# A change to a kernel

A Trainium2 kernel in raw Bass. Each change is traced through the code before it is run; then its result is given, and at the end why.

## The inputs

From the reference program:

~~~python
kernel_name = 'mk_adj_resnorm_d2_adj_r2_5be5c9'
~~~

The reference program's inputs, by name, type and shape:

~~~text
x: float32 [16, 512, 384]
adj: float32 [16, 512, 512]
L0_gnn_Wq: float32 [384, 384]
L0_gnn_bq: float32 [384]
L0_gnn_Wk: float32 [384, 384]
L0_gnn_bk: float32 [384]
L0_gnn_Wv: float32 [384, 384]
L0_gnn_bv: float32 [384]
L0_gnn_beta: float32 []
L1_gnn_W_left: float32 [2, 384, 384]
L1_gnn_W_right: float32 [2, 384, 384]
L1_gnn_W_lin: float32 [2, 384, 384]
L1_gnn_b_lin: float32 [2, 384]
L1_gnn_ln_a: float32 [2, 384]
L1_gnn_ln_b: float32 [2, 384]
~~~

## The kernel

This version passes the check below. Parts that the changes do not touch are left out, as marked.

~~~python
from contextlib import ExitStack
import concourse.bass as bass
from concourse import mybir
from concourse.alu_op_type import AluOpType as ALU
F32 = mybir.dt.float32
F32R = mybir.dt.float32r
ACT = mybir.ActivationFunctionType
NB, N, D, H = 16, 512, 384, 12
HD = D // H
P = 128
NT = N // P
DC = D // P
HG = P // HD
NEG = 9.0e15
BIG = 3.0e38
def wait(eng, sem, value):
    if isinstance(value, int) and value <= 0:
        return
    eng.wait_ge(sem, value)
def settle(eng, i, passed):
    if not isinstance(i, int):
        eng.sem_inc(passed, 1)
class Shared:
    def __init__(self, nc, ctx):
        def sb(name, shape, dt=F32):
            return ctx.enter_context(nc.sbuf_tensor(name, shape, dt))
        def sem(name):
            return ctx.enter_context(nc.semaphore(name))
        self.weights = [sb(f"weights{n}", [P, 2, DC, D], F32R) for n in range(3)]
        self.ident = sb("ident", [P, P])
        self.x_raw = sb("x_raw", [P, NT * D])
        self.y = sb("y", [P, NT, D])
        self.aT0 = sb("aT0", [P, NT, N])
        self.up0 = [sb(f"up0_{t}", [P, N - t * P]) for t in range(NT)]
        self.tri_low = sb("tri_low", [P, P])
        self.tri_up = sb("tri_up", [P, P])
        self.pick_low = sb("pick_low", [P, P], mybir.dt.uint32)
        self.diag_t = sb("diag_t", [P, P])
        with ExitStack() as early:
            def over(name, shape, dt=F32):
                return early.enter_context(nc.sbuf_tensor(name, shape, dt))
            stages = [over(f"w_stage{n}", [P, DC, D]) for n in range(2)]
            over("beside_stages", [P, 2 * DC * (N - D)])
            self.bias0 = over("bias0", [P, NT, N])
            self.q_part = [over(f"q_part{s}", [P, N], F32R) for s in range(2)]
            self.k_part = [over(f"k_part{s}", [P, N], F32R) for s in range(2)]
            self.v0 = over("v_sb0", [P, NT, D])
            self.bias_t = over("bias_t", [P, N])
        self.xs = sb("xs", [P, 2, DC, N], F32R)
        self.m_left = sb("m_left", [P, 2, DC, N], F32R)
        self.m_right = sb("m_right", [P, 2, DC, N], F32R)
# ... lines 52 to 54 left out
        self.p_done, self.p_hi, self.p_lo = sem("p_done"), sem("p_hi"), sem("p_lo")
        self.xin_loaded, self.a_loaded0, self.diag_step = sem("xin_loaded"), sem("a_loaded0"), sem("diag_step")
        self.masks_ready, self.x1_stored = sem("masks_ready"), sem("x1_stored")
def build_diagonal(nc, pool, shared, aT, up, t, done):
    wait(pool, shared.diag_step, done)
    nc.gpsimd.tensor_tensor(shared.diag_t[:, :], aT[:, t, t * P:(t + 1) * P], shared.tri_low[:, :],
                            ALU.mult).then_inc(shared.diag_step, 1)
    nc.gpsimd.tensor_tensor(up[t][:, 0:P], up[t][:, 0:P], shared.tri_up[:, :],
                            ALU.mult).then_inc(shared.diag_step, 1)
    wait(pool, shared.diag_step, done + 2)
    nc.gpsimd.tensor_tensor(up[t][:, 0:P], up[t][:, 0:P], shared.diag_t[:, :],
                            ALU.add).then_inc(shared.diag_step, 1)
def make_identity(nc, pool, ident, sem):
    pool.memset(ident[:, :], 0.0).then_inc(sem, 1)
    pool.wait_ge(sem, 1)
    pool.affine_select(out=ident[:, :], in_=ident[:, :], compare_op=ALU.not_equal, fill=1.0, base=0,
                       pattern=[[-1, P]], channel_multiplier=1).then_inc(sem, 1)
def phase_a(nc, shared, x, xT, adj, Wq, bq, Wk, bk, Wv, bv, beta, first_weights, adjT, x1_dram):
    SLOTS = 6
    SUBS = HG * NT
    TILES = SLOTS * SUBS
    RING = 8
    ITERS = NB // 2
    PASSES = ((0, 0), (0, 1), (1, 0))
    SCALE = -1.0 / float(HD) ** 0.5
    PE_Q, PE_K, PE_O = (3, 4, 6), (7, 8, 10), 10
    PE_V_EVEN, PE_V_ODD = (0, 0, 1), (13, 14, 15)
    ACT_Q, ACT_O, ACT_K, ACT_X = 7, 7, 11, (11, 12, 13)
    DVE_V_EVEN, DVE_INVERT, DVE_Q, DVE_O, DVE_K = 4, 4, 8, 10, 13
    DVE_MOMENTS = (7, 9, 13, 15)
    ACT_WEIGHTS, PE_FEATURES, ACT_FEATURES, DVE_FEATURES = (8, 10, 12), (3, 7, 11), (5, 9, 13), (6, 10, 14)
    with ExitStack() as ctx:
        def sb(name, shape, dt=F32):
            return ctx.enter_context(nc.sbuf_tensor(name, shape, dt))
        def ps(name, shape):
            return ctx.enter_context(nc.psum_tensor(name, shape, F32))
        def sem(name):
            return ctx.enter_context(nc.semaphore(name))
# ... lines 93 to 123 left out
        ps_w = [ps(f"ps_w{r}", [P, N]) for r in range(2)]
# ... lines 125 to 142 left out
        def groups(i, k):
            return i * SLOTS + k
        def graphs(i, k):
            return i * 2 + k // 3
        def tiles(i, k, t):
            return i * TILES + k * SUBS + t
        def before(i, k):
            return (i, k - 1) if k else (i - 1, SLOTS - 1)
        def is_first(i, k):
            return isinstance(i, int) and i == 0 and k == 0
        def has_group(i, k, ahead):
            return not (isinstance(i, int) and i * SLOTS + k + ahead >= NB * 3)
        def has_graph(i, k, ahead):
            return not (isinstance(i, int) and i * 2 + k // 3 + ahead >= NB)
        def in_last(i):
            return isinstance(i, int) and i == ITERS - 1
        def tile_before(i, k, t):
            return (i, k, t - HG) if t >= HG else (*before(i, k), t + SUBS - HG)
        def run(eng, body):
            body(0)
            with eng.Fori(1, ITERS - 1) as i:
                body(i)
            body(ITERS - 1)
        block = ctx.enter_context(nc.Block())
        STACK_DMAS = 3 * HG * 16
        @block.sync
        def _(sp):
            def settle_sp(value):
                settle(sp, value, passed_sp)
            def load_xT(b):
                sp.dma_start(xT_f[:, :, :], xT[b].rearrange("(c p) n -> p c n", p=P)).then_inc(xT_loaded, 16)
            def load_adj(b, u):
                sp.dma_start(bias[u][:, :, :], adj[b].rearrange("(t p) n -> p t n", p=P)).then_inc(adj_loaded[u], 16)
            def load_x(b):
                sp.dma_start(x_nat[:, :, :], x[b].rearrange("(t p) d -> p t d", p=P)).then_inc(xn_loaded, 16)
            def store_x1(b):
                wait(sp, x1_ready, b + 1)
                settle_sp(b + 1)
                sp.dma_start(x1_dram[b].rearrange("(t p) d -> p t d", p=P), y[:, :, :]).then_inc(x1_stored, 16)
# ... lines 182 to 197 left out
            def load_phase_b():
                sp.wait_ge(k_done, NB * 3)
                sp.wait_ge(pv_done, (NB - 1) * 3 * NT)
                for n, src in enumerate(first_weights):
                    sp.dma_start(shared.stages[n], src.rearrange("(c p) o -> p c o", p=P)).then_inc(w_staged[n], 16)
                sp.wait_ge(x_lo, NB * DC)
                sp.wait_ge(x1_stored, (NB - 2) * 16)
                sp.dma_start(shared.x_raw[:, :].rearrange("p (t d) -> p t d", d=D),
                             x1_dram[0].rearrange("(t p) d -> p t d", p=P)).then_inc(shared.xin_loaded, 16)
                sp.dma_start(shared.aT0[:, :, :], adjT[0].rearrange("(t p) n -> p t n", p=P)).then_inc(shared.a_loaded0, 16)
                for t in range(NT):
                    sp.dma_start(shared.up0[t][:, :], adj[0][t * P:(t + 1) * P, t * P:N]).then_inc(shared.a_loaded0, 16)
# ... lines 210 to 247 left out
        def _(pe):
            def project_qk(i, k, ahead, w, out, part):
                c = (k + ahead) % 3
                s, t = PASSES[part]
                for h in range(DC):
                    last = nc.tensor.matmul(out[:, :], w[:, s, h, c * P:(c + 1) * P], xTs[:, t, h, :],
                                            start=(part == 0 and h == 0), stop=(part == 2 and h == DC - 1))
                return last
            def project_v(n, part):
                s, t = PASSES[part]
                for h in range(DC):
                    last = nc.tensor.matmul(ps_w[1 - n % 2][:, 0:D], xTs[:, s, h, n * P:(n + 1) * P],
                                            wv[:, t, h, :], start=(part == 0 and h == 0),
                                            stop=(part == 2 and h == DC - 1))
                if part == 2:
                    last.then_inc(v_done, 1)
            def scores(i, k, t):
                n, j = divmod(t, HG)
                if t == 0:
                    wait(pe, q_stacked, (groups(i, k) + 1) * STACK_DMAS)
                    wait(pe, k_stacked, (groups(i, k) + 1) * STACK_DMAS)
                wait(pe, masked, tiles(i, k, t) - 2)
                nc.tensor.matmul(ps_s[(k * SUBS + t) % 3][:, :], q_stack[k % 3][:, j, n * P:(n + 1) * P],
                                 k_stack[k % 3][:, j, :], start=True, stop=True).then_inc(s_done, 1)
            def transpose_p(i, k, t):
                wait(pe, exp_done, tiles(i, k, t) + 1)
                wait(pe, pt_odd if t % 2 else pt_even, i * (TILES // 2) + k * (SUBS // 2) + t // 2)
                for m in range(NT):
                    last = nc.tensor.transpose(ps_t[t % 2][:, m * P:(m + 1) * P],
                                               sm[:, t % RING, m * P:(m + 1) * P], ident[:, :])
                last.then_inc(t_done, 1)
# ... lines 279 to 292 left out
            def transpose_o(i, k):
                wait(pe, o_out, groups(i, k) + 1)
                for n in range(NT):
                    last = nc.tensor.transpose(ps_w[0][:, n * P:(n + 1) * P], oT[:, n * P:(n + 1) * P],
                                               ident[:, :])
                last.then_inc(ot_done, 1)
# ... lines 299 to 344 left out
            def features(c):
                if c == 0:
                    pe.wait_ge(shared.xin_loaded, 16)
                    pe.wait_ge(k_lo, NB * 3)
                else:
                    pe.wait_ge(shared.p_lo, c)
                for n in range(NT):
                    last = nc.tensor.transpose(ps_w[1][:, n * P:(n + 1) * P],
                                               shared.x_raw[:, n * D + c * P:n * D + (c + 1) * P], ident[:, :])
                last.then_inc(shared.p_done, 1)
            def side(r):
                m, c = divmod(r - DC, DC)
                if c == 0:
                    pe.wait_ge(shared.w_split[m], 4)
                if r == DC + 1:
                    pe.wait_ge(normed, NB * 3)
                pe.wait_ge(shared.p_lo, max(DC, r - 1))
                n_mm = 0
                for s, t in ((0, 0), (1, 0), (0, 1)):
                    for h in range(DC):
                        n_mm += 1
                        last = nc.tensor.matmul(ps_w[r % 2][:, :], shared.weights[m][:, s, h, c * P:(c + 1) * P],
                                                xTs[:, t, h, :], start=(n_mm == 1), stop=(n_mm == 9))
                last.then_inc(shared.p_done, 1)
            def weights_split(done, part):
                pe.wait_ge(done, 2 if part == 2 else 1)
            def first_qk(n):
                for part in range(3):
# ... lines 373 to 387 left out
            for n in range(NT):
                pe.wait_ge((k_lo, q_lo, v_out, v_out)[n], max(1, n - 1))
                for part in range(3):
                    project_v(n, part)
            pe.wait_ge(v_out, 4)
            first_qk(1)
            def body(i):
                for k in range(SLOTS):
                    for t in range(SUBS):
                        scores(i, k, t)
                        if t >= HG or not is_first(i, k):
                            transpose_p(*tile_before(i, k, t))
                        share(i, k, t)
                        if in_last(i) and k == SLOTS - 1 and t in PE_FEATURES:
                            features(PE_FEATURES.index(t))
# ... lines 403 to 413 left out
        def _(act):
            def split_x(b, c):
                if c == 0:
                    wait(act, xT_loaded, b * 16 + 16)
                nc.scalar.copy(xTs[:, 0, c, :], xT_f[:, c, :]).then_inc(x_hi, 1)
            def part_hi(i, k, ahead, src, done, col, part, stacked, out):
                c = (k + ahead) % 3
                n = groups(i, k) + ahead
                wait(act, done, n + 1)
                wait(act, stacked, n * STACK_DMAS)
                nc.scalar.activation(part[0][:, :], src[:, :], ACT.Identity, bias=col[:, c:c + 1]).then_inc(out, 1)
            def exps(i, k, t):
                n, j = divmod(t, HG)
                wait(act, masked, tiles(i, k, t) + 1)
                tile = sm[:, t % RING, :]
                nc.scalar.activation(tile, tile, ACT.Exp, bias=least[:, t % RING:t % RING + 1], scale=-1.0,
                                     accum_out=sums[k % 2][:, n, j:j + 1]).then_inc(exp_done, 1)
            def copy_pT(i, k, t):
                n, j = divmod(t, HG)
                wait(act, t_done, tiles(i, k, t) + 1)
                wait(act, pv_done, groups(i, k) * NT + n - 1)
                nc.scalar.copy(pT[n % 2][:, j, :, :],
                               ps_t[1][:, :].rearrange("p (m q) -> p m q", m=NT)).then_inc(pt_odd, 1)
            def copy_o(i, k):
                wait(act, pv_done, (groups(i, k) + 1) * NT)
                wait(act, ot_done, groups(i, k))
                nc.scalar.copy(oT[:, :], ps_o[:, :]).then_inc(o_out, 1)
            def weights_hi(n, w, stage, scale, done, nth=0):
                wait(act, w_staged[n], 16 + nth * 16)
                nc.scalar.activation(w[:, 0, :, :], stage, ACT.Copy, scale=scale).then_inc(done, 1)
            def features_hi(c):
                act.wait_ge(shared.p_done, c + 1)
                if c == 0:
                    act.wait_ge(wq_split, 4)
                    act.wait_ge(wk_split, 4)
                nc.scalar.copy(xTs[:, 0, c, :], ps_w[1][:, :]).then_inc(shared.p_hi, 1)
            def side_hi(r):
                m, c = divmod(r - DC, DC)
                act.wait_ge(shared.p_done, r + 1)
                nc.scalar.copy((shared.m_left, shared.m_right)[m][:, 0, c, :], ps_w[r % 2][:, :]).then_inc(shared.p_hi, 1)
            for c in range(DC):
                split_x(0, c)
# ... lines 456 to 496 left out
        def _(dve):
            def weights_lo(w, stage, scale, done):
                wait(dve, done, 1)
                nc.vector.scalar_tensor_tensor(w[:, 1, :, :], stage, scale, w[:, 0, :, :].bitcast(F32),
                                               ALU.mult, ALU.subtract).then_inc(done, 1)
            def part_lo(i, k, ahead, src, hi, col, part, stacked, out):
                c = (k + ahead) % 3
                n = groups(i, k) + ahead
                wait(dve, hi, n + 1)
                wait(dve, stacked, n * STACK_DMAS)
                nc.vector.scalar_tensor_tensor(part[1][:, :], src[:, :], col[:, c:c + 1], part[0][:, :].bitcast(F32),
                                               ALU.add, ALU.subtract).then_inc(out, 1)
            def mask(i, k, t):
                wait(dve, s_done, tiles(i, k, t) + 1)
                wait(dve, t_done, tiles(i, k, t) - RING + 1)
                if k % 3 == 0 and t == 0:
                    wait(dve, bias_step, (graphs(i, k) + 1) * 3 * NT)
                settle(dve, i, passed_dve)
                nc.vector.tensor_tensor_reduce(out=sm[:, t % RING, :], in0=ps_s[(k * SUBS + t) % 3][:, :],
                                               in1=bias[k // 3][:, t // HG, :],
                                               scale=1.0, scalar=BIG, op0=ALU.add, op1=ALU.min,
                                               accum_out=least[:, t % RING:t % RING + 1]).then_inc(masked, 1)
            def copy_pT(i, k, t):
                n, j = divmod(t, HG)
                wait(dve, t_done, tiles(i, k, t) + 1)
                wait(dve, pv_done, groups(i, k) * NT + n - 1)
                nc.vector.tensor_copy(pT[n % 2][:, j, :, :],
                                      ps_t[0][:, :].rearrange("p (m q) -> p m q", m=NT)).then_inc(pt_even, 1)
            def invert(i, k):
                wait(dve, exp_done, tiles(i, k, SUBS))
                wait(dve, normed, groups(i, k))
                nc.vector.reciprocal(rinv[:, :, :], sums[k % 2][:, :, :]).then_inc(rinv_done, 1)
            def normalise(i, k):
                g = k % 3
                wait(dve, ot_done, groups(i, k) + 1)
                wait(dve, rinv_done, groups(i, k) + 1)
                if g == 0:
                    wait(dve, y_ready, graphs(i, k))
                nc.vector.tensor_tensor(
                    att[:, :, g * P:(g + 1) * P].rearrange("p n (j d) -> p n j d", j=HG),
                    ps_w[0][:, :].rearrange("p (n j d) -> p n j d", n=NT, j=HG),
                    rinv[:, :, :].unsqueeze(3).to_broadcast([P, NT, HG, HD]), ALU.mult).then_inc(normed, 1)
            def values(b, u, n):
                wait(dve, v_done, b * NT + n + 1)
                nc.vector.tensor_tensor(v_sb[u][:, n, :], ps_w[1 - n % 2][:, 0:D], bv_row[:, :],
                                        ALU.add).then_inc(v_out, 1)
            def moments(b, n):
                if n == 0:
                    wait(dve, y_ready, b + 1)
                nc.vector.bn_stats(stats[:, n, :], y[:, n, :]).then_inc(bn_done, 1)
            def mean_var(b):
                wait(dve, bn_done, (b + 1) * NT)
                settle(dve, b, passed_dve)
                for n in range(NT):
                    last = nc.vector.bn_aggr(mv[:, n, :], stats[:, n, :])
                last.then_inc(mv_done, 1)
            def first_bias(n):
                if n == 0:
                    dve.wait_ge(adj_loaded[0], 16)
                    dve.wait_ge(consts, 3)
                wait(dve, bias_step, 3 * n)
                nc.vector.tensor_scalar(bias_t[:, :], bias[0][:, n, :], 0.0, NEG, ALU.is_le,
                                        ALU.mult).then_inc(bias_step, 1)
                dve.wait_ge(bias_step, 3 * n + 1)
                nc.vector.tensor_scalar(bias[0][:, n, :], bias[0][:, n, :], beta_neg[:, 0:1], None,
                                        ALU.mult).then_inc(bias_step, 1)
                dve.wait_ge(bias_step, 3 * n + 2)
                nc.vector.tensor_tensor(bias[0][:, n, :], bias[0][:, n, :], bias_t[:, :],
                                        ALU.add).then_inc(bias_step, 1)
            def features_lo(c):
                dve.wait_ge(shared.p_hi, c + 1)
                nc.vector.tensor_tensor(xTs[:, 1, c, :], ps_w[1][:, :], xTs[:, 0, c, :].bitcast(F32),
                                        ALU.subtract).then_inc(shared.p_lo, 1)
            def side_lo(r):
                m, c = divmod(r - DC, DC)
                dve.wait_ge(shared.p_hi, r + 1)
                to = (shared.m_left, shared.m_right)[m]
                nc.vector.tensor_tensor(to[:, 1, c, :], ps_w[r % 2][:, :], to[:, 0, c, :].bitcast(F32),
                                        ALU.subtract).then_inc(shared.p_lo, 1)
            def finish_last(step):
                b = NB - 1
                if step == 0:
                    wait(dve, normed, NB * 3)
                    wait(dve, xn_loaded, NB * 16)
                    wait(dve, x1_stored, b * 16)
                    nc.vector.tensor_tensor(y[:, :, :], att[:, :, :], x_nat[:, :, :], ALU.add).then_inc(y_ready, 1)
                    for n in range(NT):
                        moments(b, n)
# ... lines 585 to 648 left out
        def _(pool):
            def build_bias(b, u, pair):
                wait(pool, adj_loaded[u], pair * 16 + 16)
                for n in range(NT):
# ... lines 653 to 662 left out
                    nc.gpsimd.tensor_tensor(bias[u][:, n, :], bias[u][:, n, :], bias_t[:, :],
                                            ALU.add).then_inc(bias_step, 1)
            def residual(b):
                wait(pool, normed, b * 3 + 3)
                wait(pool, xn_loaded, b * 16 + 16)
                wait(pool, x1_stored, b * 16)
                nc.gpsimd.tensor_tensor(y[:, :, :], att[:, :, :], x_nat[:, :, :], ALU.add).then_inc(y_ready, 1)
            def inverse_std(b):
                wait(pool, mv_done, b + 1)
                settle(pool, b, passed_pool)
                nc.gpsimd.tensor_scalar(var_e[:, :], mv[:, :, 1], 1e-5, None, ALU.add).then_inc(var_done, 1)
                wait(pool, var_done, b + 1)
                nc.gpsimd.tensor_tensor(rstd[:, :], var_e[:, :], half_neg[:, :], ALU.pow).then_inc(rstd_done, 1)
            def layernorm(b):
                wait(pool, rstd_done, b + 1)
                settle(pool, b, passed_pool)
                for n in range(NT):
                    last = nc.gpsimd.tensor_scalar(y[:, n, :], y[:, n, :], mv[:, n, 0:1], rstd[:, n:n + 1],
                                                   ALU.subtract, ALU.mult)
                last.then_inc(x1_ready, 1)
            def split_x(b):
                for c in range(DC):
                    wait(pool, x_hi, b * DC + c + 1)
                    nc.gpsimd.tensor_tensor(xTs[:, 1, c, :], xT_f[:, c, :], xTs[:, 0, c, :].bitcast(F32),
                                            ALU.subtract).then_inc(x_lo, 1)
            def weights_lo(n):
                w = shared.weights[n]
                pool.wait_ge(shared.w_split[n], 3)
                nc.gpsimd.tensor_tensor(w[:, 1, :, :], shared.stages[n], w[:, 0, :, :].bitcast(F32),
                                        ALU.subtract).then_inc(shared.w_split[n], 1)
# ... lines 693 to 721 left out
            nc.gpsimd.tensor_scalar(tri_up[:, :], tri_low[:, :], -1.0, 1.0, ALU.mult, ALU.add)
            nc.gpsimd.tensor_copy(shared.pick_low[:, :], tri_low[:, :]).then_inc(masks_ready, 1)
            pool.wait_ge(masks_ready, 3)
            pool.wait_ge(shared.a_loaded0, (NT + 1) * 16)
# ... lines 726 to 728 left out
def phase_b(nc, shared, x1_dram, adj, adjT, WT_left, WT_right, WT_lin, b_lin, ln_a, ln_b, ln_a0, ln_b0, out):
    SLOTS = 4
    ITERS = NB // 2
    OUTS = 3 * DC + NT
    HW = D + 2
    EPS_LN, EPS_SUM = 1e-3, 1e-10
    PASSES = ((0, 0), (0, 1), (1, 0))
    with ExitStack() as ctx:
        def sb(name, shape, dt=F32):
            return ctx.enter_context(nc.sbuf_tensor(name, shape, dt))
        def ps(name, shape):
            return ctx.enter_context(nc.psum_tensor(name, shape, F32))
        def sem(name):
            return ctx.enter_context(nc.semaphore(name))
# ... lines 743 to 746 left out
        a_col, b_col = sb("a_col", [P, DC]), sb("b_col", [P, DC])
        a_row, lb_row = sb("a_row", [P, D]), sb("lb_row", [P, D])
        identb, pick_low = shared.ident, shared.pick_low
        half = sb("half", [P, NT])
        half_negb = sb("half_negb", [P, NT])
        aT = [shared.aT0, sb("aT1", [P, NT, N])]
        up = [shared.up0, [sb(f"up1_{t}", [P, N - t * P]) for t in range(NT)]]
        x_in = shared.x_raw[:, :].rearrange("p (t d) -> p t d", d=D)
        x_res = shared.y
        z = sb("z", [P, NT, D])
        hT = [shared.xs, sb("hT1", [P, 2, DC, N], F32R)]
        h_f = [sb(f"h_f{r}", [P, N]) for r in range(2)]
        m_left, m_right = shared.m_left, shared.m_right
        vals = sb("vals", [P, 2, NT, HW], F32R)
        e_row = [sb(f"e_row{r}", [P, N]) for r in range(3)]
        e_diag = sb("e_diag", [P, P])
        e_part = sb("e_part", [P, 2, NT, N], F32R)
        row_sum = sb("row_sum", [P, NT])
        stats, mv = sb("statsb", [P, NT, 6]), sb("mvb", [P, NT, 2])
        var_c, std, den, dens, fac = (sb("var_c", [P, NT]), sb("std", [P, NT]), sb("den", [P, NT]),
                                      sb("dens", [P, NT]), sb("fac", [P, NT]))
        stats2, mv2, var2, rstd2 = (sb("stats2", [P, NT, 6]), sb("mv2", [P, NT, 2]), sb("var2", [P, NT]),
                                    sb("rstd2", [P, NT]))
        ps_p = [ps(f"ps_p{r}", [P, N]) for r in range(2)]
        ps_u = [ps(f"ps_u{r}", [P, N]) for r in range(4)]
        ps_c = [ps(f"ps_c{r}", [P, N]) for r in range(2)]
        rows_loaded, constb = sem("rows_loaded"), sem("constb")
        w1_staged, w1_split = [sem(f"w1_staged{n}") for n in range(3)], [sem(f"w1_split{n}") for n in range(3)]
        passed_dve, passed_pool, passed_sp = sem("passedb_dve"), sem("passedb_pool"), sem("passedb_sp")
        xin_loaded, xres_loaded, a_loaded = (shared.xin_loaded, sem("xres_loaded"),
                                             [shared.a_loaded0, sem("a_loaded1")])
        diag_step = shared.diag_step
        p_done, p_hi, p_full, p_lo = shared.p_done, shared.p_hi, sem("p_full"), shared.p_lo
        u_done, u_read, u_ready, u_exp = sem("u_done"), sem("u_read"), sem("u_ready"), sem("u_exp")
        e_ready, e_hi, e_lo = sem("e_ready"), sem("e_hi"), sem("e_lo")
        c_done, c_read, c_stats, c_mv = sem("c_done"), sem("c_read"), sem("c_stats"), sem("c_mv")
        f_step, den_ready, f_ready, z_ready = sem("f_step"), sem("den_ready"), sem("f_ready"), sem("z_ready")
        affine_a, affine_done, res_done = sem("affine_a"), sem("affine_done"), sem("res_done")
        r_stats, r_mv, r_var, r_rstd = sem("r_stats"), sem("r_mv"), sem("r_var"), sem("r_rstd")
        out_ready, out_stored = sem("out_ready"), sem("out_stored")
        def slots(i, k):
            return i * SLOTS + k
        def is_first(i, k):
            return isinstance(i, int) and i == 0 and k == 0
        def is_last(i, k):
            return isinstance(i, int) and i == ITERS - 1 and k == SLOTS - 1
        def before(i, k):
            return (i, k - 1) if k else (i - 1, SLOTS - 1)
        def after(i, k):
            return (i, k + 1) if k < SLOTS - 1 else (i + 1, 0)
        def finals(i, k):
            return i * 2 + k - 2
        def bank(k, r):
            return (k * OUTS + r) % 2
        def feature_bank(k, c):
            return ps_p[bank(k, c)] if c < 2 else ps_c[0]
        def run(eng, body):
            body(0)
            with eng.Fori(1, ITERS - 1) as i:
                body(i)
            body(ITERS - 1)
        VAL = 3 * DC
        LAYER1 = ((w_left[1], WT_left[1], z[:, 0:DC, :]), (w_right[1], WT_right[1], x_res[:, 0:DC, :]),
                  (w_lin[1], WT_lin[1], aT[1][:, 0:DC, 0:D]))
        DIAG_STEPS = 3 * NT
        ROW_FEATURES = 1
        block = ctx.enter_context(nc.Block())
        @block.sync
        def _(sp):
            def settle_sp(value):
                settle(sp, value, passed_sp)
            def load_adj(b, u):
                sp.dma_start(aT[u][:, :, :], adjT[b].rearrange("(t p) n -> p t n", p=P)).then_inc(a_loaded[u], 16)
                for t in range(NT):
                    sp.dma_start(up[u][t][:, :], adj[b][t * P:(t + 1) * P, t * P:N]).then_inc(a_loaded[u], 16)
            def load_x(b):
                sp.dma_start(x_in[:, :, :], x1_dram[b].rearrange("(t p) d -> p t d", p=P)).then_inc(xin_loaded, 16)
            def load_res(b):
                sp.dma_start(x_res[:, :, :], x1_dram[b].rearrange("(t p) d -> p t d", p=P)).then_inc(xres_loaded, 16)
            def store_out(b):
                wait(sp, out_ready, b + 1)
                settle_sp(b + 1)
                sp.dma_start(out[b].rearrange("(t p) d -> p t d", p=P), x_res[:, :, :]).then_inc(out_stored, 16)
                wait(sp, out_stored, b * 16 + 16)
                settle_sp(b * 16 + 16)
            sp.wait_ge(shared.x1_stored, NB * 16)
            sp.wait_ge(p_done, DC)
            load_x(1)
            for n, (w, src, stage) in enumerate(LAYER1):
                sp.dma_start(stage, src.rearrange("(c p) o -> p c o", p=P)).then_inc(w1_staged[n], 16)
            for dst, src in ((a_col, ln_a0), (b_col, ln_b0)):
                sp.dma_start(dst[:, :], src).then_inc(rows_loaded, 16)
            for dst, src in ((b_row[0], b_lin[0]), (b_row[1], b_lin[1]), (a_row, ln_a[1]), (lb_row, ln_b[1])):
                sp.dma_start(dst[:, :], src.partition_broadcast(P)).then_inc(rows_loaded, 16)
            sp.wait_ge(w1_split[2], 2)
            load_adj(1, 1)
            sp.wait_ge(w1_split[1], 2)
            load_res(0)
            def body(i):
                for k in range(SLOTS):
                    last_iter = isinstance(i, int) and i == ITERS - 1
                    if k in (0, 3) and not (k == 3 and last_iter) and not is_first(i, k):
                        b = i * 2 + (1 if k == 0 else 2)
                        wait(sp, p_done, slots(i, 0) * OUTS + DC if k == 0 else slots(i, 1) * OUTS + DC)
                        settle_sp(slots(i, 0) * OUTS + DC if k == 0 else slots(i, 1) * OUTS + DC)
                        load_x(b)
                    if k == 3 and not last_iter:
                        wait(sp, e_ready, slots(i, 3) * NT)
                        settle_sp(slots(i, 3) * NT)
                        load_adj(i * 2 + 2, 0)
                    if k == 0 and not (isinstance(i, int) and i == 0):
                        wait(sp, e_ready, slots(i, 0) * NT)
                        settle_sp(slots(i, 0) * NT)
                        load_adj(i * 2 + 1, 1)
                        store_out(i * 2 - 2)
                        load_res(i * 2 - 1)
                    if k == 1 and not (isinstance(i, int) and i == 0):
                        store_out(i * 2 - 1)
                        load_res(i * 2)
            run(sp, body)
            store_out(NB - 2)
            load_res(NB - 1)
            store_out(NB - 1)
        @block.tensor
        def _(pe):
            def features(i, k, c):
# ... lines 873 to 877 left out
                if c < 2:
                    wait(pe, p_lo, slots(i, k) * OUTS + c - 1)
                else:
                    wait(pe, c_read, (slots(i, k) - 2) * NT + 3)
                for n in range(NT):
                    last = nc.tensor.transpose(feature_bank(k, c)[:, n * P:(n + 1) * P],
                                               src[:, n, c * P:(c + 1) * P], identb[:, :])
                last.then_inc(p_done, 1)
            def sides(i, k):
                l = k // 2
                wait(pe, p_hi, slots(i, k) * OUTS + DC)
                for m, w in enumerate((w_left[l], w_right[l])):
                    if isinstance(i, int) and i == 0 and k == 2:
                        pe.wait_ge(w1_split[m], 2)
                    for c in range(DC):
                        r = DC + m * DC + c
                        wait(pe, p_lo, slots(i, k) * OUTS + r - 1)
                        n_mm = 0
                        for s, t in ((0, 0), (1, 0), (0, 1)):
                            if t == 1 and r == DC:
                                wait(pe, p_lo, slots(i, k) * OUTS + DC)
                            for h in range(DC):
                                n_mm += 1
                                last = nc.tensor.matmul(ps_p[bank(k, r)][:, :], w[:, s, h, c * P:(c + 1) * P],
                                                        hT[k % 2][:, t, h, :], start=(n_mm == 1), stop=(n_mm == 9))
                        last.then_inc(p_done, 1)
            def values(i, k):
                l = k // 2
                if isinstance(i, int) and i == 0 and k == 2:
                    pe.wait_ge(w1_split[2], 2)
                for n in range(NT):
                    r = VAL + n
                    wait(pe, p_lo, slots(i, k) * OUTS + r - 1)
                    n_mm = 0
                    for s, t in PASSES:
                        for h in range(DC):
                            n_mm += 1
                            last = nc.tensor.matmul(ps_p[bank(k, r)][:, 0:D], hT[k % 2][:, s, h, n * P:(n + 1) * P],
                                                    w_lin[l][:, t, h, :], start=(n_mm == 1), stop=(n_mm == 9))
                    last.then_inc(p_done, 1)
            def scores(i, k, t):
                wait(pe, u_read, slots(i, k) * NT + t - 1)
                if t == 0:
                    wait(pe, p_lo, slots(i, k) * OUTS + 3 * DC)
                for side, (m, lo, hi) in enumerate(((m_left, 0, max(2, t + 1) * P),
                                                    (m_right, min(t, NT - 2) * P, N))):
                    n_mm = 0
                    for s, q in PASSES:
                        for h in range(DC):
                            n_mm += 1
                            last = nc.tensor.matmul(ps_u[(2 * t + side) % 4][:, lo:hi],
                                                    m[:, s, h, t * P:(t + 1) * P], hT[k % 2][:, q, h, lo:hi],
                                                    start=(n_mm == 1), stop=(n_mm == 9))
                last.then_inc(u_done, 1)
            def context(i, k):
                wait(pe, e_lo, slots(i, k) * NT + NT)
                wait(pe, p_lo, slots(i, k) * OUTS + OUTS)
                for n in range(NT):
                    wait(pe, c_read, slots(i, k) * NT + n - 1)
                    n_mm = 0
                    for t in range(NT):
                        for s, q in PASSES:
                            n_mm += 1
                            last = nc.tensor.matmul(ps_c[n % 2][:, 0:HW], e_part[:, s, t, n * P:(n + 1) * P],
                                                    vals[:, q, t, :], start=(n_mm == 1), stop=(n_mm == 3 * NT))
                    last.then_inc(c_done, 1)
            pe.wait_ge(shared.w_split[2], 4)
            pe.wait_ge(constb, 1)
            def body(i):
                for k in range(SLOTS):
                    if not is_first(i, k):
                        context(*before(i, k))
                    values(i, k)
                    for t in range(NT):
                        scores(i, k, t)
                        if t == ROW_FEATURES and not is_last(i, k):
                            for c in range(DC):
                                features(*after(i, k), c)
                    if not is_last(i, k):
                        sides(*after(i, k))
# ... lines 958 to 960 left out
        def _(act):
            def features_hi(i, k, c):
                wait(act, p_done, slots(i, k) * OUTS + c + 1)
                src = feature_bank(k, c)
                if k < 2:
                    nc.scalar.copy(hT[k % 2][:, 0, c, :], src[:, :]).then_inc(p_hi, 1)
                else:
                    nc.scalar.activation(hT[k % 2][:, 0, c, :], src[:, :], ACT.Relu, bias=b_col[:, c:c + 1],
                                         scale=a_col[:, c:c + 1]).then_inc(p_hi, 1)
                    wait(act, p_lo, slots(i, k) * OUTS + c - 1)
                    nc.scalar.activation(h_f[c % 2][:, :], src[:, :], ACT.Relu, bias=b_col[:, c:c + 1],
                                         scale=a_col[:, c:c + 1]).then_inc(p_full, 1)
            def sides_hi(i, k, r):
                m = m_left if r < 2 * DC else m_right
                wait(act, p_done, slots(i, k) * OUTS + r + 1)
                nc.scalar.copy(m[:, 0, r % DC, :], ps_p[bank(k, r)][:, :]).then_inc(p_hi, 1)
            def values_hi(i, k):
                for n in range(NT):
                    wait(act, p_done, slots(i, k) * OUTS + VAL + n + 1)
                    nc.scalar.copy(vals[:, 0, n, 0:D], ps_p[bank(k, VAL + n)][:, 0:D]).then_inc(p_hi, 1)
            def exp_row(i, k, t):
                wait(act, u_ready, slots(i, k) * NT + t + 1)
                nc.scalar.activation(e_row[t % 3][:, :], e_row[t % 3][:, :], ACT.Exp,
                                     scale=1.0 / float(D) ** 0.5).then_inc(u_exp, 1)
            def row_hi(i, k, t):
                wait(act, e_ready, slots(i, k) * NT + t + 1)
                nc.scalar.copy(e_part[:, 0, t, :], e_row[t % 3][:, :]).then_inc(e_hi, 1)
            def body(i):
                for k in range(SLOTS):
                    values_hi(i, k)
                    if is_first(i, k):
                        for n, (w, src, stage) in enumerate(LAYER1):
                            act.wait_ge(w1_staged[n], 16)
                            nc.scalar.copy(w[:, 0, :, :], stage).then_inc(w1_split[n], 1)
                        act.wait_ge(rows_loaded, 6 * 16)
                    nxt = None if is_last(i, k) else after(i, k)
                    exp_row(i, k, 0)
                    if nxt:
                        features_hi(*nxt, 0)
                    exp_row(i, k, 1)
                    row_hi(i, k, 0)
                    if nxt:
                        features_hi(*nxt, 1)
                        features_hi(*nxt, 2)
                    row_hi(i, k, 1)
                    exp_row(i, k, 2)
                    row_hi(i, k, 2)
                    exp_row(i, k, 3)
                    if nxt:
                        sides_hi(*nxt, DC)
                    row_hi(i, k, 3)
                    if nxt:
                        for r in range(DC + 1, 3 * DC):
                            sides_hi(*nxt, r)
            run(act, body)
        @block.vector
        def _(dve):
            def features_lo(i, k, c):
                wait(dve, p_hi, slots(i, k) * OUTS + c + 1)
                if k < 2:
                    whole = feature_bank(k, c)
                else:
                    wait(dve, p_full, (i * 2 + k - 2) * DC + c + 1)
                    whole = h_f[c % 2]
                nc.vector.tensor_tensor(hT[k % 2][:, 1, c, :], whole[:, :], hT[k % 2][:, 0, c, :].bitcast(F32),
                                        ALU.subtract).then_inc(p_lo, 1)
            def sides_lo(i, k, r):
                m = m_left if r < 2 * DC else m_right
                wait(dve, p_hi, slots(i, k) * OUTS + r + 1)
                nc.vector.tensor_tensor(m[:, 1, r % DC, :], ps_p[bank(k, r)][:, :],
                                        m[:, 0, r % DC, :].bitcast(F32), ALU.subtract).then_inc(p_lo, 1)
            def values_lo(i, k):
                for n in range(NT):
                    wait(dve, p_hi, slots(i, k) * OUTS + VAL + n + 1)
                    nc.vector.tensor_tensor(vals[:, 1, n, 0:D], ps_p[bank(k, VAL + n)][:, 0:D],
                                            vals[:, 0, n, 0:D].bitcast(F32), ALU.subtract).then_inc(p_lo, 1)
            def mask_row(i, k, t):
                u, row, at = k % 2, e_row[t % 3], t * P
                left, right = ps_u[(2 * t) % 4], ps_u[(2 * t + 1) % 4]
                wait(dve, u_done, slots(i, k) * NT + t + 1)
                wait(dve, u_ready, slots(i, k) * NT + t)
                wait(dve, e_lo, slots(i, k) * NT + max(t - 2, 0))
                if t == 0 and k < 2:
                    wait(dve, diag_step, (i * 2 + k + 1) * DIAG_STEPS)
# ... lines 1045 to 1051 left out
            def weigh_row(i, k, t):
                row = e_row[t % 3]
                wait(dve, u_exp, slots(i, k) * NT + t + 1)
                nc.vector.tensor_tensor(row[:, :], row[:, :], aT[k % 2][:, t, :], ALU.mult).then_inc(e_ready, 1)
            def context_out(i, k):
                for n in range(NT):
                    wait(dve, c_done, slots(i, k) * NT + n + 1)
                    nc.vector.tensor_copy(row_sum[:, n:n + 1], ps_c[n % 2][:, D:D + 1])
                    nc.vector.scalar_tensor_tensor(z[:, n, :], b_row[k // 2][:, :], ps_c[n % 2][:, D:D + 1],
                                                   ps_c[n % 2][:, 0:D], ALU.mult, ALU.add).then_inc(c_read, 1)
                    if n:
                        moments(i, k, n - 1)
# ... lines 1064 to 1069 left out
            def moments(i, k, n):
                wait(dve, c_read, slots(i, k) * NT + n + 1)
                nc.vector.bn_stats(stats[:, n, :], z[:, n, :]).then_inc(c_stats, 1)
            def scale_context(i, k):
                wait(dve, den_ready, slots(i, k) + 1)
                nc.vector.reciprocal(fac[:, :], dens[:, :]).then_inc(f_ready, 1)
                wait(dve, f_ready, slots(i, k) + 1)
                for n in range(NT):
                    last = nc.vector.tensor_scalar(z[:, n, :], z[:, n, :], mv[:, n, 0:1], fac[:, n:n + 1],
                                                   ALU.subtract, ALU.mult)
                last.then_inc(z_ready, 1)
            def residual(b, step):
                pair = slice(step % 2 * 2, step % 2 * 2 + 2)
                if step < 2:
                    wait(dve, affine_done, b * 2 + step + 1)
                    wait(dve, xres_loaded, b * 16 + 16)
                    nc.vector.scalar_tensor_tensor(x_res[:, pair, :], z[:, pair, :], 0.0, x_res[:, pair, :],
                                                   ALU.max, ALU.add).then_inc(res_done, 1)
                    return
                wait(dve, res_done, b * 2 + step - 1)
# ... lines 1090 to 1098 left out
            def layernorm(b):
                wait(dve, r_rstd, b + 1)
                for n in range(NT):
                    last = nc.vector.tensor_scalar(x_res[:, n, :], x_res[:, n, :], mv2[:, n, 0:1], rstd2[:, n:n + 1],
                                                   ALU.subtract, ALU.mult)
                last.then_inc(out_ready, 1)
# ... lines 1105 to 1154 left out
            dve.wait_ge(affine_a, 2 * NB - 1)
            nc.vector.tensor_tensor(first_part, first_part, lb_row[:, :].unsqueeze(1).to_broadcast([P, 2, D]),
                                    ALU.add).then_inc(affine_done, 1)
            for step in (0, 2, 1, 3):
                residual(NB - 1, step)
            layernorm(NB - 1)
        @block.gpsimd
        def _(pool):
            def diagonals(b, u, pair):
                wait(pool, a_loaded[u], (pair + 1) * (NT + 1) * 16)
                for t in range(NT):
                    build_diagonal(nc, pool, shared, aT[u], up[u], t, b * DIAG_STEPS + 3 * t)
            def denominators(i, k):
                n = slots(i, k)
                wait(pool, c_mv, n + 1)
                wait(pool, f_ready, n)
                settle(pool, i, passed_pool)
                nc.gpsimd.tensor_scalar(var_c[:, :], mv[:, :, 1], D / (D - 1.0), None, ALU.mult).then_inc(f_step, 1)
                nc.gpsimd.tensor_scalar(den[:, :], row_sum[:, :], EPS_LN, EPS_LN * EPS_SUM, ALU.mult,
                                        ALU.add).then_inc(f_step, 1)
                wait(pool, f_step, n * 3 + 2)
                nc.gpsimd.tensor_tensor(std[:, :], var_c[:, :], half[:, :], ALU.pow).then_inc(f_step, 1)
                wait(pool, f_step, n * 3 + 3)
                nc.gpsimd.tensor_tensor(dens[:, :], std[:, :], den[:, :], ALU.add).then_inc(den_ready, 1)
            def row_lo(i, k, t):
                wait(pool, e_hi, slots(i, k) * NT + t + 1)
                nc.gpsimd.tensor_tensor(e_part[:, 1, t, :], e_row[t % 3][:, :], e_part[:, 0, t, :].bitcast(F32),
                                        ALU.subtract).then_inc(e_lo, 1)
            def affine(i, k, part, step):
                b = finals(i, k)
                rows = z[:, 2 * part:2 * part + 2, :]
                row, done = ((a_row, affine_a), (lb_row, affine_done))[step]
                if step == 0:
                    wait(pool, z_ready, slots(i, k) + 1)
                else:
                    wait(pool, affine_a, b * 2 + part + 1)
                nc.gpsimd.tensor_tensor(rows, rows, row[:, :].unsqueeze(1).to_broadcast([P, 2, D]),
                                        (ALU.mult, ALU.add)[step]).then_inc(done, 1)
            def inverse_std(i, b):
                wait(pool, r_mv, b + 1)
                settle(pool, i, passed_pool)
                nc.gpsimd.tensor_scalar(var2[:, :], mv2[:, :, 1], 1e-5, None, ALU.add).then_inc(r_var, 1)
                wait(pool, r_var, b + 1)
                nc.gpsimd.tensor_tensor(rstd2[:, :], var2[:, :], half_negb[:, :], ALU.pow).then_inc(r_rstd, 1)
            for n, (w, src, stage) in enumerate(LAYER1):
                pool.wait_ge(w1_split[n], 1)
                nc.gpsimd.tensor_tensor(w[:, 1, :, :], stage, w[:, 0, :, :].bitcast(F32),
                                        ALU.subtract).then_inc(w1_split[n], 1)
            pool.wait_ge(constb, 1)
            pool.wait_ge(rows_loaded, 6 * 16)
            def body(i):
                for k in range(SLOTS):
                    bi, bk = before(i, k)
                    final = bk >= 2 and not is_first(i, k)
                    if not is_first(i, k):
                        denominators(bi, bk)
                    if final:
                        affine(bi, bk, 0, 0)
                        affine(bi, bk, 0, 1)
                        affine(bi, bk, 1, 0)
                    row_lo(i, k, 0)
                    if final:
                        affine(bi, bk, 1, 1)
                    for t in range(1, NT):
                        row_lo(i, k, t)
                    if final:
                        inverse_std(i, finals(bi, bk))
# ... lines 1222 to 1232 left out
def gnn_kernel(nc, x, xT, adj, adjT, Wq, bq, Wk, bk, Wv, bv, beta, WT_left, WT_right, WT_lin, b_lin, ln_a, ln_b, ln_a0, ln_b0, out):
    x1_dram = nc.dram_tensor("x1_scratch", [NB, N, D], F32, kind="Internal").ap()
    with ExitStack() as ctx:
        shared = Shared(nc, ctx)
        phase_a(nc, shared, x, xT, adj, Wq, bq, Wk, bk, Wv, bv, beta, (WT_left[0], WT_right[0], WT_lin[0]), adjT,
                x1_dram)
        nc.all_engine_barrier()
        phase_b(nc, shared, x1_dram, adj, adjT, WT_left, WT_right, WT_lin, b_lin, ln_a, ln_b, ln_a0, ln_b0, out)
def kernel(x, adj, L0_gnn_Wq, L0_gnn_bq, L0_gnn_Wk, L0_gnn_bk, L0_gnn_Wv, L0_gnn_bv, L0_gnn_beta,
# ... lines 1242 to 1245 left out
    def by_chunk(v):
        return np.transpose(np.reshape(v, (DC, P)))
# ... lines 1248 to 1258 left out
    for name, a in ins.items():
        a = np.ascontiguousarray(a)
        arrays[f"in_{name}"] = a
        aps.append(nc.dram_tensor(f"in_{name}", a.shape, mybir.dt.from_np(a.dtype), kind="ExternalInput").ap())
    out = nc.dram_tensor("out_0", (NB, N, D), F32, kind="ExternalOutput").ap()
# ... lines 1264 to 1266 left out
~~~

## The check

Each version is built for the chip and then run in the instruction-level simulator with its race detector on. The run must end, and the outputs must be finite and agree with the reference within bounds. A version can fail by a data race, a semaphore race, a deadlock, NaN or inf, wrong values, a read of memory that it has not written, or a refusal by the build. The simulator fills memory that was never written with NaN and refuses most reads of bytes that still belong to an earlier tile.

## Change 1, to the kernel above

~~~diff
--- before.py
+++ after.py
@@ -36,6 +36,8 @@
         self.tri_up = sb("tri_up", [P, P])
         self.pick_low = sb("pick_low", [P, P], mybir.dt.uint32)
         self.diag_t = sb("diag_t", [P, P])
+        self.h_ends0 = sb("h_ends0", [P, DC, 2, P])
+        self.m_left0, self.m_right3 = sb("m_left0", [P, DC, P]), sb("m_right3", [P, DC, P])
         with ExitStack() as early:
             def over(name, shape, dt=F32):
                 return early.enter_context(nc.sbuf_tensor(name, shape, dt))
@@ -64,6 +66,8 @@
     wait(pool, shared.diag_step, done + 2)
     nc.gpsimd.tensor_tensor(up[t][:, 0:P], up[t][:, 0:P], shared.diag_t[:, :],
                             ALU.add).then_inc(shared.diag_step, 1)
+def ends_of(rows):
+    return rows[:, :].rearrange("p (t n) -> p t n", n=P)[:, 0:NT:NT - 1, :]
 def make_identity(nc, pool, ident, sem):
     pool.memset(ident[:, :], 0.0).then_inc(sem, 1)
     pool.wait_ge(sem, 1)
@@ -564,11 +568,16 @@
                 nc.vector.tensor_tensor(bias[0][:, n, :], bias[0][:, n, :], bias_t[:, :],
                                         ALU.add).then_inc(bias_step, 1)
             def features_lo(c):
+                dve.wait_ge(shared.p_done, c + 1)
+                nc.vector.tensor_copy(shared.h_ends0[:, c, :, :], ends_of(ps_w[1]))
                 dve.wait_ge(shared.p_hi, c + 1)
                 nc.vector.tensor_tensor(xTs[:, 1, c, :], ps_w[1][:, :], xTs[:, 0, c, :].bitcast(F32),
                                         ALU.subtract).then_inc(shared.p_lo, 1)
             def side_lo(r):
                 m, c = divmod(r - DC, DC)
+                dve.wait_ge(shared.p_done, r + 1)
+                corner = (slice(0, P), slice(N - P, N))[m]
+                nc.vector.tensor_copy((shared.m_left0, shared.m_right3)[m][:, c, :], ps_w[r % 2][:, corner])
                 dve.wait_ge(shared.p_hi, r + 1)
                 to = (shared.m_left, shared.m_right)[m]
                 nc.vector.tensor_tensor(to[:, 1, c, :], ps_w[r % 2][:, :], to[:, 0, c, :].bitcast(F32),
@@ -756,6 +765,8 @@
         z = sb("z", [P, NT, D])
         hT = [shared.xs, sb("hT1", [P, 2, DC, N], F32R)]
         h_f = [sb(f"h_f{r}", [P, N]) for r in range(2)]
+        h_ends = [shared.h_ends0, sb("h_ends1", [P, DC, 2, P])]
+        m_left0, m_right3 = shared.m_left0, shared.m_right3
         m_left, m_right = shared.m_left, shared.m_right
         vals = sb("vals", [P, 2, NT, HW], F32R)
         e_row = [sb(f"e_row{r}", [P, N]) for r in range(3)]
@@ -919,8 +930,12 @@
                 wait(pe, u_read, slots(i, k) * NT + t - 1)
                 if t == 0:
                     wait(pe, p_lo, slots(i, k) * OUTS + 3 * DC)
-                for side, (m, lo, hi) in enumerate(((m_left, 0, max(2, t + 1) * P),
-                                                    (m_right, min(t, NT - 2) * P, N))):
+                for side, (m, lo, hi) in enumerate(((m_left, 0, (t + 1) * P), (m_right, t * P, N))):
+                    if hi - lo == P:
+                        for h in range(DC):
+                            last = nc.tensor.matmul(ps_u[(2 * t + side) % 4][:, lo:hi], (m_left0, m_right3)[side][:, h, :],
+                                                    h_ends[k % 2][:, h, side, :], start=(h == 0), stop=(h == DC - 1))
+                        continue
                     n_mm = 0
                     for s, q in PASSES:
                         for h in range(DC):
@@ -1016,16 +1031,23 @@
         @block.vector
         def _(dve):
             def features_lo(i, k, c):
-                wait(dve, p_hi, slots(i, k) * OUTS + c + 1)
                 if k < 2:
+                    wait(dve, p_done, slots(i, k) * OUTS + c + 1)
                     whole = feature_bank(k, c)
                 else:
                     wait(dve, p_full, (i * 2 + k - 2) * DC + c + 1)
                     whole = h_f[c % 2]
+                nc.vector.tensor_copy(h_ends[k % 2][:, c, :, :], ends_of(whole))
+                wait(dve, p_hi, slots(i, k) * OUTS + c + 1)
                 nc.vector.tensor_tensor(hT[k % 2][:, 1, c, :], whole[:, :], hT[k % 2][:, 0, c, :].bitcast(F32),
                                         ALU.subtract).then_inc(p_lo, 1)
             def sides_lo(i, k, r):
                 m = m_left if r < 2 * DC else m_right
+                wait(dve, p_done, slots(i, k) * OUTS + r + 1)
+                if r < 2 * DC:
+                    nc.vector.tensor_copy(m_left0[:, r % DC, :], ps_p[bank(k, r)][:, 0:P])
+                else:
+                    nc.vector.tensor_copy(m_right3[:, r % DC, :], ps_p[bank(k, r)][:, N - P:N])
                 wait(dve, p_hi, slots(i, k) * OUTS + r + 1)
                 nc.vector.tensor_tensor(m[:, 1, r % DC, :], ps_p[bank(k, r)][:, :],
                                         m[:, 0, r % DC, :].bitcast(F32), ALU.subtract).then_inc(p_lo, 1)
~~~

### Trace

1. Hunks, in order.
 - `Shared`: adds `h_ends0` [P,3,2,128], `m_left0` and `m_right3` [P,3,128], all F32, before the `early` overlay.
 - `ends_of`: a view of column blocks 0 and 3 of a 512-wide row.
 - Phase A `features_lo`, `side_lo`: a DVE wait on `p_done` and a `tensor_copy` from `ps_w`, ahead of the `p_hi` wait.
 - Phase B: `h_ends` pair and aliases.
 - `scores`: side 0 is `0:(t+1)*P`, side 1 is `t*P:N`; a 128-wide span uses three F32 matmuls.
 - Phase B `features_lo`, `sides_lo`: extra DVE copies, and waits on `p_done`.

2. `scores` spans. t=0: left 0:128 (narrow), right 0:512. t=1: left 0:256, right 128:512. t=2: left 0:384, right 256:512. t=3: left 0:512, right 384:512 (narrow). The narrow case therefore occurs only as (t=0, side 0) and (t=3, side 1). The old code wrote 0:256 and 256:512 in those two cases. Whether `mask_row` reads the dropped columns is in lines left out. The old left span at t=0 ended at 256 and the old right span at t=3 began at 256, so a full-row read was never backed by those groups. No printed line reads the dropped columns.

3. Operands of the narrow product. The old stationary operand was `m[:, s, h, t*P:(t+1)*P]`: columns 0:128 of left at t=0 and 384:512 of right at t=3. `sides_lo` copies `[:, 0:P]` into `m_left0[:, r % DC, :]` and `[:, N-P:N]` into `m_right3`. For r=3,4,5 and 6,7,8, `r % 3` is 0,1,2 each time. The moving operand is block 0 or 3, and `0:NT:NT-1` = `0:4:3` yields exactly {0,3}. `h_ends[k%2][:, h, side, :]` picks 0 for left and 3 for right. The mapping agrees, and unsplit F32 is not less accurate than three split passes. Both operands are F32 in SBUF with 128 contraction partitions and 128 columns, output 512 bytes inside one bank.

4. PSUM groups. The banks are `(2*t+side)%4`: t=0 uses 0 and 1, t=1 uses 2 and 3, t=2 uses 0 and 1, t=3 uses 2 and 3. Each narrow group has `start=(h==0)` and sole use of its bank. The `u_read` wait at the top of `scores` still covers reuse. `last` at t=3 is the narrow matmul, so `u_done` still fires on the final one. The Trainium skill's TensorE page says matmuls start and complete in program order, so side 0 is complete too.

5. Who writes the new buffers before slot 0? Phase A's `features_lo(c)` fills `h_ends0` for c=0..2. `side_lo(r)` for r=3..8 fills both corners: m=0 gives `slice(0,P)`, m=1 gives `slice(N-P,N)`. The `side` matmuls use bank `ps_w[r % 2]`, the same index as the copy. `nc.all_engine_barrier()` follows. For slot 1, `features(*after(0,0), c)` and `sides` lead DVE to write `h_ends1` and both corners. All reads have a writer.

6. Are the copies, which carry no increment, complete when PE reads? DVE issues the copy, then the `tensor_tensor` with `.then_inc(p_lo, 1)`. The skill describes VectorE as strict FIFO; its warning is about same-engine read-after-write forwarding. Here the `tensor_tensor` does not read the copy, and its later completion covers it. PE waits `p_lo >= slots*25... ` at t=0; OUTS needs checking: 3*3+4 = 13, so the value is slots*13+9, reached after r=8. Both corners and all `h_ends` chunks precede that increment.

7. Overwriting while read. For slot n+1, `m_left0` is written after `p_done >= (n+1)*13+4`. PE issues `sides(*after)` after all four `scores` of slot n, so that count implies both narrow reads finished. `m_right3` needs count +7, later still. `h_ends[(n+1)%2]` is written during slot n after `features`, issued after `scores(n,1)`; its last readers were slot n-1. With n=0, 1, 30 the buffer parity alternates and this holds, including 3→0 across iterations because SLOTS is even.

8. k>=2 path. DVE waits `p_full`, which ACT posts after writing `h_f[c%2]`, then copies ends and then waits `p_hi`. ACT reuses `h_f[0]` at c=2 only after `p_lo >= base+1`, posted by the `tensor_tensor` behind the copy. The data is the full ReLU result, the right match for layer 2.

9. Bank reuse by PE. `ps_p` is rewritten after `p_lo` of the chunk two earlier, and that increment follows the new copy. `ps_c[0]` at c=2 is next written by `context`, behind `p_lo` for all 13. In phase A, `features` c waits `p_lo >= c`, and `side` waits `max(DC, r-1)`: r=5 waits 4, which is after r=3's copy of the same bank. No write meets the new reads.

10. Does DVE now read PSUM beside ACT? Yes: for k<2 features, all sides and the phase A tail, both engines start on the same `p_done` value, and ACT's `nc.scalar.copy` reads the bank DVE's copy reads. Formerly `p_hi` ordered them. The skill's PSUM page lists ScalarE-read with VectorE-read on one bank and quadrant as a collision on silicon. Whether the simulator's detector counts two reads is not stated in the check; an ordinary race needs a write, and neither engine writes here. This remains the open risk.

11. Deadlock. The new `p_done` waits use the same values ACT already waits on before posting the `p_hi` DVE needs, so they add no dependency. `p_done` is raised only by PE, in order, and never cleared. No new ambiguity over which increment satisfies it.

12. Space, phase B, bytes per partition. Shared: 27648+512+6144+6144+8192+5120+2048+36864 = 92672, plus 6144 new = 98816. Local printed: 77816 with the new 3072. The hidden lines must hold layer-1 weights (27648 if alike) and `b_row` (3072). Total is about 207352 against about 212,800 usable. Phase A cannot be formed exactly, with lines 93 to 123 left out; growth there is 6144. The additions precede `early`, and the overlay (36864 on both sides) keeps its internal alignment.

13. Forecast: values, ordering and initialisation all close. The riskiest new access is DVE's `tensor_copy` from the bank ACT reads; as for memory contents, the `p_done` wait before it and the `p_lo` increment after it close it against every writer. The residual doubts are a detector that also flags paired reads, and phase A's unseen space total. A pass is the likelier result.

Verdict before the run: it passes the check (chance of passing: 72 in 100).

### Result

The version failed with a data race.

~~~text
PsumBankConflict: PSUM bank conflict (core 0): DVE READ(ps_w1) and the earlier Activation READ(ps_w1) both use PSUM bank 7, partitions 0-31, and nothing orders them: the earlier instruction is Activation instruction #1331 and engine DVE is only synchronized with Activation instructions through #1327.
Prior Instruction I-7142 : ACT TensorCopy wait:S[w_split1]>=4 out=[dt.float32r@xs_set:[[3072, 128], [1, 512]]] in=[dt.float32@ps_w1_set:[[512, 128], [1, 512]]]  update:S[p_hi]++1
Current Instruction I-9245 : DVE TensorCopy wait:S[p_done]>=1 out=[dt.float32@h_ends0_set:[[768, 128], [1, 256]]] in=[dt.float32@ps_w1_set:[[512, 128], [384, 2], [1, 128]]] 
~~~

## Trying a fix

Step 10 found this: `features_lo` copies `ps_w[1]` after `p_done` >= 1, unordered after Activation #1331, which raises `p_hi`. `side_lo` and phase B's `features_lo` (`k < 2`) and `sides_lo` repeat it. Each PSUM copy has to follow its `p_hi` wait.

~~~diff
--- before.py
+++ after.py
@@ -569,15 +569,13 @@
                                         ALU.add).then_inc(bias_step, 1)
             def features_lo(c):
-                dve.wait_ge(shared.p_done, c + 1)
+                dve.wait_ge(shared.p_hi, c + 1)
                 nc.vector.tensor_copy(shared.h_ends0[:, c, :, :], ends_of(ps_w[1]))
-                dve.wait_ge(shared.p_hi, c + 1)
                 nc.vector.tensor_tensor(xTs[:, 1, c, :], ps_w[1][:, :], xTs[:, 0, c, :].bitcast(F32),
                                         ALU.subtract).then_inc(shared.p_lo, 1)
             def side_lo(r):
                 m, c = divmod(r - DC, DC)
-                dve.wait_ge(shared.p_done, r + 1)
+                dve.wait_ge(shared.p_hi, r + 1)
                 corner = (slice(0, P), slice(N - P, N))[m]
                 nc.vector.tensor_copy((shared.m_left0, shared.m_right3)[m][:, c, :], ps_w[r % 2][:, corner])
-                dve.wait_ge(shared.p_hi, r + 1)
                 to = (shared.m_left, shared.m_right)[m]
                 nc.vector.tensor_tensor(to[:, 1, c, :], ps_w[r % 2][:, :], to[:, 0, c, :].bitcast(F32),
@@ -1032,6 +1030,6 @@
         def _(dve):
             def features_lo(i, k, c):
+                wait(dve, p_hi, slots(i, k) * OUTS + c + 1)
                 if k < 2:
-                    wait(dve, p_done, slots(i, k) * OUTS + c + 1)
                     whole = feature_bank(k, c)
                 else:
@@ -1039,15 +1037,13 @@
                     whole = h_f[c % 2]
                 nc.vector.tensor_copy(h_ends[k % 2][:, c, :, :], ends_of(whole))
-                wait(dve, p_hi, slots(i, k) * OUTS + c + 1)
                 nc.vector.tensor_tensor(hT[k % 2][:, 1, c, :], whole[:, :], hT[k % 2][:, 0, c, :].bitcast(F32),
                                         ALU.subtract).then_inc(p_lo, 1)
             def sides_lo(i, k, r):
                 m = m_left if r < 2 * DC else m_right
-                wait(dve, p_done, slots(i, k) * OUTS + r + 1)
+                wait(dve, p_hi, slots(i, k) * OUTS + r + 1)
                 if r < 2 * DC:
                     nc.vector.tensor_copy(m_left0[:, r % DC, :], ps_p[bank(k, r)][:, 0:P])
                 else:
                     nc.vector.tensor_copy(m_right3[:, r % DC, :], ps_p[bank(k, r)][:, N - P:N])
-                wait(dve, p_hi, slots(i, k) * OUTS + r + 1)
                 nc.vector.tensor_tensor(m[:, 1, r % DC, :], ps_p[bank(k, r)][:, :],
                                         m[:, 0, r % DC, :].bitcast(F32), ALU.subtract).then_inc(p_lo, 1)
~~~

Each PSUM copy now follows ACT's read of the same bank through `p_hi`, and still precedes the `p_lo` increment that lets PE reuse the bank. The waits return to the values and order of the passing kernel, so no new cycle or space appears. The doubt left is hidden: the first run stopped before phase B's narrow matmuls, and the lines of `mask_row` left out could read dropped columns. A pass is likely. Chance of passing: 87 in 100.

The patched version passed the check.

The run confirms the whole patch under the check; the patched version was not run on a chip, and no run tested the four places one by one. It cures the fault and gives up only the copies' overlap with ACT's reads. The claim "has to follow its `p_hi` wait" is too strong: the collision rule would also be met if ACT waited for an increment on DVE's copy, since either order separates the readers. Whether that order closes a cycle depends in part on DVE's instruction order in lines left out. Both narrow products stay.

## Why change 1 failed

The rule is in the message and on the PSUM page that step 10 cites: two engines on one bank and quadrant collide, reads against reads included. If they overlap on a chip, reads mostly return wrong data and status is 1004. Before the change, in the four functions that the patch edits, each DVE read of these banks came behind a wait for the increment that ACT's read of the same chunk posts, so those two reads could not meet.

The trace in hindsight. Step 10 found the exact pair and then discounted it: "an ordinary race needs a write, and neither engine writes here". It left open whether the checker counts two reads. The printed check does not say so, but the PSUM page that the step cites counts ScalarE-read with VectorE-read as a collision, and the failing run reports it.

Step 13 repeats the slip by closing the access only "against every writer". The `p_lo` increment after the copy orders later PE writes and does not order the copy against ACT's read.

Step 6 writes the wait as `slots*25...` before correcting it to 13 per slot, so the target is slots*13+9. Step 9 gives a wrong reason for `ps_c[0]`: the next `context` waits for the 13 `p_lo` increments of its own slot, which end before the c=2 chunk of the following slot. What protects that chunk is `sides`, issued by PE before `context`, which waits for `p_lo` to reach `DC` increments into the following slot; the conclusion stands.

Step 11 holds: the added waits close no cycle. The pass of the patched version, which keeps the narrow products and the new buffers, shows that the check finds no fault of values, space or deadlock in them. It also settles the doubt about the columns that step 2 could not follow into `mask_row`, as far as the check reaches.

To carry over. When a change lets a second engine read a PSUM bank earlier, look for an order between the two readers themselves, by one semaphore or through a chain of them. A shared wait on the producer releases both at once, and two unordered reads of one bank and quadrant already conflict.
